# A change to a kernel

A Trainium2 kernel in raw Bass. Each change is traced through the code before it is run; then its result is given, and at the end why.

## The inputs

From the reference program:

~~~python
kernel_name = 'mk_vit_tower_d1_tok_img4096_r4_020dea'
~~~

The reference program's inputs, by name, type and shape:

~~~text
x: float32 [32, 64, 64, 2]
L0_tok_A_abslog: float32 [64, 64]
L0_tok_A_phase: float32 [64, 64]
L0_attn_wq: float32 [1024, 1024]
L0_attn_wk: float32 [1024, 1024]
L0_attn_wv: float32 [1024, 1024]
L0_attn_wo: float32 [1024, 1024]
L0_ffn_qweight: int32 [8, 1024, 32]
L0_ffn_lut4: float32 [1024, 16]
L0_ffn_lut8: float32 [1024, 256]
L0_ffn_bias: float32 [1024]
~~~

## The kernel

This version passes the check below. Parts that the changes do not touch are left out, as marked.

~~~python
from contextlib import ExitStack
import numpy as np
import concourse.bass as bass
import concourse.mybir as mybir
F32, F16, I32, U16 = mybir.dt.float32, mybir.dt.float16, mybir.dt.int32, mybir.dt.uint16
ALU, ACT, AX = mybir.AluOpType, mybir.ActivationFunctionType, mybir.AxisListType
P = 128
IMAGES, T, N = 32, 64, 64
L = 1024
TOKENS = IMAGES * T
TILES = TOKENS // P
IMGS = P // T
HEADS, HD = 32, 32
KT = L // P
HALF = 512
# ... lines 16 to 20 left out
XS, WS = 16.0, 64.0
# ... lines 22 to 25 left out
UNDER_TWO_PI = 6.283185005187988
# ... lines 27 to 33 left out
LUT = 16
# ... lines 35 to 37 left out
TERMS = LUT - 1
# ... lines 39 to 53 left out
def build(nc, a, out):
    ctx = ExitStack()
    with ctx:
# ... lines 57 to 65 left out
        ident = sb("ident", [P, P], F32)
# ... lines 67 to 104 left out
        B = carver()
        scores = B(F32, 2, CH, T)
        o_n = B(F32, L)
        o_t = B(F16, 2, KT, P)
# ... lines 109 to 114 left out
        h_res = rot
# ... lines 116 to 119 left out
        dq_w = B(F32, HALF)
# ... lines 121 to 124 left out
        dq_t = B(F16, 4, 2, P)
        stats, statc = B(F32, 12), B(F32, 12)
        mv, mvc = B(F32, 2), B(F32, 2)
        rstd, rstdc = B(F32, 2), B(F32, 2)
        mx = B(F32, 2, CH)
        inv = B(F32, CH)
        C = carver()
        C(F32, 3 * L)
        bias = C(F32, L)
        SLOTS = 4
        hc = C(F32, SLOTS, L)
        xc_t = C(F16, 2, 2, KT, P)
        xn = C(F32, 2, L)
        wf = weights[:, 0:KT, :, :].rearrange("p k s o -> p (k s o)").rearrange("p (k s t o) -> p k s t o", k=4, s=2, t=DQ_STEPS)
        banks = [ctx.enter_context(nc.psum_tensor(f"bank{i}", [P, HALF], F32)) for i in range(8)]
        G, M = banks[0:3], banks[3:7]
        out_bank = banks[7]
        S = {n: sem(n) for n in (
            "const_loaded ab_loaded c_loaded_0 c_loaded_1 w_loaded_0 w_loaded_1 w_loaded_2 w_loaded_3 table_step turns_ready table_sin logs_ready powers_ready table_ready x_ready gp_ready "
            "q1_ready q2_ready w_mult wt_mult w_ready mixed h0_copied h0_stored_0 h0_stored_1 w_hi w_lo "
            "h_loaded dq_masked dq_termed dq_sum ln_step var_ready rstd_ready xn_ready xt_pe xt_hi xt_lo "
            "q_pe q_scaled q_rotated qt_pe qt_hi qt_lo q_stacked k_pe k_scaled k_rotated kt_pe kt_hi kt_lo k_stacked "
# ... lines 147 to 153 stand in the diff
            def link(self, ins):
                self.n += 1
                ins.then_inc(self.s, 1)
# ... lines 157 to 165 left out
        def _(sp):
            for dst, name in ((abslog, "abslog_t"), (phase, "phase_t"), (mults_s, "c_mults")):
                sp.dma_start(dst, a[name]).then_inc(S["ab_loaded"], 16)
            for dst, name in ((ident[:], "c_ident"), (rot_c[:], "c_rot"), (mask[:], "c_mask"), (shifts[:], "c_shifts")):
                sp.dma_start(dst, a[name]).then_inc(S["const_loaded"], 16)
            def load_piece(m, slot, first=False):
                if not first:
                    sp.wait_ge(S["w_lo"], m - STAGES + 1)
                sp.dma_start(w_stage[:, slot], a["w_t"][m]).then_inc(S[f"w_loaded_{slot}"], 16)
# ... lines 175 to 212 left out
            def turn(t, more, more_ln):
# ... lines 214 to 216 left out
                if not (isinstance(t, int) and t == 0):
                    sp.wait_ge(S["dq_sum"], TERMS * t)
# ... lines 219 to 226 left out
                sp.dma_start(h_res.rearrange("p (a l) -> p a l", a=L1), h0_rows[t]).then_inc(S["res_loaded"], 16)
                if not more:
                    prefetch_c()
                sp.wait_ge(S["dqt_lo"], t + 1)
                if more:
# ... lines 232 to 238 stand in the diff
                sp.dma_start(hc[:, slot], h1_dram[t]).then_inc(S[f"hc_loaded_{slot}"], 16)
            def prefetch_c():
                sp.wait_ge(S["v_pe"], 2 * TILES)
                sp.wait_ge(S["q_stacked"], 16 * 12 * TILES)
                sp.wait_ge(S["k_stacked"], 16 * 12 * TILES)
                for slot in range(SLOTS):
                    load_c(slot, slot)
                sp.wait_ge(S["dq_stored"], 16 * (DQ_STEPS - 1))
                for k in range(4):
                    sp.dma_start(wf[:, k, :, 0:DQ_STEPS - 1], wf_dram[:, 2 * k:2 * k + 2, 0:DQ_STEPS - 1]).then_inc(S["wf_loaded"], 16)
                sp.wait_ge(S["av_pe"], NCH * TILES)
                sp.dma_start(bias, a["bias_rows"]).then_inc(S["bias_loaded"], 16)
# ... lines 251 to 262 left out
            sp.wait_ge(S["h1_stored"], 16 * TILES)
            def four(g, first=False, last=False):
                for slot in range(SLOTS):
                    t = SLOTS * g + slot
                    sp.wait_ge(S["f_out"], 2 * t + 2)
                    sp.dma_start(out[t], hc[:, slot]).then_inc(S[f"out_stored_{slot}"], 16)
                    if slot and not last:
                        sp.wait_ge(S[f"out_stored_{slot - 1}"], 16 * g + 16)
                        load_c(t + 3, slot - 1)
                    elif not slot and not first:
                        sp.wait_ge(S[f"out_stored_{SLOTS - 1}"], 16 * g)
# ... lines 274 to 278 left out
            for slot in range(SLOTS):
                sp.wait_ge(S[f"out_stored_{slot}"], 16 * TILES // SLOTS)
        @block.tensor
        def _(pe):
            def mix(g, par, first=False):
# ... lines 284 to 288 left out
                for h in range(HC):
                    o = banks[2 * par + h // 2][:, (h % 2) * L2:(h % 2 + 1) * L2]
                    nc.tensor.matmul(o, w_pow[:, par, h], q1_pow[:, par, h], start=True, stop=False)
                    last = nc.tensor.matmul(o, w_pow[:, par, h], q2_pow[:, par, h], start=False, stop=True)
                    if h % 2:
                        last.then_inc(S["mixed"], 1)
# ... lines 295 to 299 left out
            def transpose8(src, b0, b1, done):
                for k in range(KT):
                    last = nc.tensor.transpose((b0 if k < 4 else b1)[:, (k % 4) * P:(k % 4 + 1) * P],
                                               src[:, k * P:(k + 1) * P], ident[:])
                    if k % 4 == 3:
                        last.then_inc(done, 1)
            def product(bank, x, w, half, done, part=(0, KT)):
                for k in range(*part):
                    for n, (xp, wp) in enumerate(((0, 0), (0, 1), (1, 0))):
                        last = nc.tensor.matmul(bank[:, :], x[:, xp, k], w(k, wp, half), start=(k == 0 and n == 0),
                                                stop=(k == KT - 1 and n == 2))
                if part[1] == KT:
                    last.then_inc(done, 1)
            def w_of(mat):
                return lambda k, part, half: weights[:, mat * KT + k, part, half * HALF:(half + 1) * HALF]
            FRONT, BACK = (0, KT // 2), (KT // 2, KT)
            Q, K, V, O = (w_of(m) for m in range(4))
            def x_transposes(t):
# ... lines 318 to 323 stand in the diff
                    pe.wait_ge(S["xt_lo"], 2 * u + 2)
                    if att and not (isinstance(t, int) and t == 0):
                        pe.wait_ge(S["h1_ready"], 2 * t - 1)
                    product(G[0], x_t, Q, 0, S["q_pe"], FRONT)
# ... lines 328 to 330 left out
                def score_chunk(c):
                    for b in range(2):
                        if c:
                            pe.wait_ge(S["s_masked"], 16 * t + 4 * c - 2 + 2 * b)
                        for h in range(4):
                            head = c * CH + b * 4 + h
                            last = nc.tensor.matmul(M[b][:, h * P:(h + 1) * P], q3[0:96, head], k3[0:96, head],
                                                    start=True, stop=True)
                        last.then_inc(S["s_pe"], 1)
                def prob_transposes(c):
                    pe.wait_ge(S["s_exp"], 8 * t + 2 * c + 2)
                    for b in range(2):
                        if c:
                            pe.wait_ge(S["pt_lo"], 8 * t + 2 * c - 1 + b)
                        for h in range(4):
                            last = nc.tensor.transpose(M[2 + b][:, h * P:(h + 1) * P], probs[:, c % 2, b * 4 + h], ident[:])
                        last.then_inc(S["pt_pe"], 1)
                def values_chunk(c):
                    pe.wait_ge(S["pt_lo"], 8 * t + 2 * c + 2)
# ... lines 350 to 353 left out
                    for h in range(CH):
# ... lines 355 to 358 left out
                        last = nc.tensor.matmul(o, p_t[:, 1, h], v_hi[:, head], start=False, stop=True)
                    last.then_inc(S["av_pe"], 1)
                if att:
                    if not (isinstance(t, int) and t == 0):
                        pe.wait_ge(S["ot_lo"], 2 * t)
# ... lines 364 to 368 left out
                if qkv:
                    if att:
                        pe.wait_ge(S["h1_ready"], 2 * t)
# ... lines 372 to 378 left out
                if att:
                    pe.wait_ge(S["dqt_lo"], t)
# ... lines 381 to 393 left out
                if qkv:
                    product(G[0], x_t, K, 1, S["k_pe"], BACK)
                    if not att:
                        pe.wait_ge(S["w_lo"], 3 * KT)
                    product(G[1], x_t, V, 0, S["v_pe"], FRONT)
# ... lines 399 to 401 left out
                if qkv:
                    product(G[1], x_t, V, 0, S["v_pe"], BACK)
                if att:
                    values_chunk(3)
                if qkv:
                    pe.wait_ge(S["k_rotated"], 4 * u + 4)
                    if att:
# ... lines 409 to 414 stand in the diff
                        pe.wait_ge(S["qt_lo"], 2 * u + 2)
                    transpose8(o_n, M[0], M[1], S["ot_pe"])
                if qkv:
                    product(G[2], x_t, V, 1, S["v_pe"], BACK)
# ... lines 419 to 435 stand in the diff
            pe.wait_ge(S["xt_lo"], 2)
            pe.wait_ge(S["w_lo"], 2 * KT)
            body(-1, False, True, False)
            x_transposes(1)
            body(0, True, True, True)
            with pe.Fori(1, TILES - 2) as t:
                body(t, True, True, True)
            body(TILES - 2, True, True, False)
# ... lines 444 to 454 stand in the diff
                    t = 2 * g + par
# ... lines 456 to 468 stand in the diff
            pair(TILES // 2 - 1, last=True)
        @block.scalar
        def _(act):
# ... lines 472 to 474 left out
            def sine(name, rows, m, sign):
                nc.scalar.activation(table[rows, :, col(name)], turns[rows, :, m], ACT.Sin,
                                     scale=sign * UNDER_TWO_PI).then_inc(S["table_sin"], 1)
            def cosine(name, rows, m, sign):
                bias_at = half_pi[rows, 0:1] if sign > 0 else half_pi[rows, 1:2]
                nc.scalar.activation(table[rows, :, col(name)], turns_abs[rows, :, m], ACT.Sin, bias=bias_at,
                                     scale=-sign * UNDER_TWO_PI).then_inc(S["table_sin"], 1)
# ... lines 482 to 496 left out
            def piece_hi(g, slot):
                act.wait_ge(S[f"w_loaded_{slot}"], 16 * (g + 1))
                nc.scalar.activation(weights[:, STAGES * g + slot, 0], w_stage[:, slot], ACT.Copy, scale=WS).then_inc(S["w_hi"], 1)
# ... lines 500 to 503 left out
            def four_chunks(g, first=False):
                for k in range(STAGES):
# ... lines 506 to 510 left out
                    for b in range(2):
# ... lines 512 to 518 left out
                        nc.scalar.activation(h0_stage[:, par, 2 * b:2 * b + 2].rearrange("p h l -> p (h l)"),
                                             banks[2 * par + b][:, :], ACT.Copy).then_inc(S["h0_copied"], 1)
# ... lines 521 to 524 left out
            def hi8(dst, b0, b1, ready, done, count, scale):
                for b, bank in enumerate((b0, b1)):
                    act.wait_ge(ready, count + b + 1)
                    nc.scalar.activation(dst[:, 0, 4 * b:4 * b + 4].rearrange("p k t -> p (k t)"), bank[:, :], ACT.Copy,
                                         scale=scale).then_inc(done, 1)
            def scale_half(u, half, bank, ready, done):
                act.wait_ge(ready, 2 * u + half + 1)
                nc.scalar.activation(rot[:, half * HALF:(half + 1) * HALF], bank[:, :], ACT.Copy, scale=rot_c[:, 0:1]).then_inc(done, 1)
            def values_half(u, half, bank):
                act.wait_ge(S["v_pe"], 2 * u + half + 1)
                act.wait_ge(S["av_pe"], NCH * u)
                nc.scalar.activation(v_hi[:, 16 * half:16 * half + 16, 0:HD], bank[:, :].rearrange("p (h d) -> p h d", d=HD),
                                     ACT.Copy, scale=XS / (XS * WS)).then_inc(S["v_hi_ready"], 1)
            def body(t, att, qkv, ln):
                u = t + 1
                def exps(c):
                    act.wait_ge(S["s_sub"], 4 * t + c + 1)
                    if c >= 2:
                        act.wait_ge(S["pt_pe"], 8 * t + 2 * c - 2)
                    else:
                        act.wait_ge(S["pt_pe"], 8 * t)
                    for i in range(IMGS):
                        r = slice(i * T, i * T + T)
                        nc.scalar.activation(probs[r, c % 2, :, i * T:i * T + T], scores[r, c % 2], ACT.Exp,
                                             scale=HD ** -0.5 / (XS * XS)).then_inc(S["s_exp"], 1)
                def p_hi(c):
                    for b in range(2):
                        act.wait_ge(S["pt_pe"], 8 * t + 2 * c + b + 1)
                        if b == 0:
                            act.wait_ge(S["av_pe"], 4 * t + c)
                        nc.scalar.activation(p_t[:, 0, 4 * b:4 * b + 4].rearrange("p k t -> p (k t)"), M[2 + b][:, :],
                                             ACT.Copy, scale=PS).then_inc(S["pt_hi"], 1)
                def dq_terms(v0, v1):
                    if v0 == 0:
                        act.wait_ge(S["lut_loaded"], 16 * t + 16)
                    for v in range(v0, v1):
                        act.wait_ge(S["dq_masked"], LUT * t + v + 1)
                        if v and not (isinstance(t, int) and TERMS * t + v <= 2):
# ... lines 563 to 568 stand in the diff
                    act.wait_ge(S["kt_pe"], 2 * u)
                    if att:
                        act.wait_ge(S["h1_stored"], 16 * t)
                    scale_half(u, 0, G[0], S["q_pe"], S["q_scaled"])
                if att:
                    p_hi(0)
                    exps(1)
                    dq_terms(0, 2)
                if qkv:
                    scale_half(u, 1, G[1], S["q_pe"], S["q_scaled"])
                if att:
                    p_hi(1)
                    dq_terms(2, 4)
                    exps(2)
                    exps(3)
                    dq_terms(4, 6)
                if qkv:
                    act.wait_ge(S["q_stacked"], 16 * 12 * u)
                    hi8(q_t, M[0], M[1], S["qt_pe"], S["qt_hi"], 2 * u, 1.0)
                    if not att:
                        pieces_hi(3 * KT, 3 * KT + KT // 2)
                    scale_half(u, 0, G[2], S["k_pe"], S["k_scaled"])
# ... lines 591 to 602 stand in the diff
                    if not att:
                        pieces_hi(3 * KT + KT // 2, PIECES)
                        act.wait_ge(S["zeros_ready"], 1)
                    values_half(u, 0, G[1])
                if att:
                    dq_terms(12, 14)
                    act.wait_ge(S["wo_pe"], 2 * t)
                    hi8(o_t, M[0], M[1], S["ot_pe"], S["ot_hi"], 2 * t, 1.0)
                    dq_terms(14, 16)
                if qkv:
                    values_half(u, 1, G[2])
# ... lines 614 to 623 stand in the diff
                piece_hi(m // STAGES, m % STAGES)
            body(-1, False, True, False)
            hi8(x_t, M[2], M[3], S["xt_pe"], S["xt_hi"], 2, XS)
            body(0, True, True, True)
            with act.Fori(1, TILES - 2) as t:
                body(t, True, True, True)
            body(TILES - 2, True, True, False)
            body(TILES - 1, True, False, False)
# ... lines 632 to 638 stand in the diff
                    c_turn(2 * g + par, par)
        @block.vector
        def _(dve):
            V = nc.vector
# ... lines 643 to 647 left out
            V.memset(carrier[:], 0.0).then_inc(S["carrier_ready"], 1)
            dve.wait_ge(S["carrier_ready"], 1)
            dve.wait_ge(S["ab_loaded"], 48)
            ph_k, u_turn = g_t1, g_t2
            st.link(V.tensor_scalar(ph_k, phase, 1.0 / TWO_PI, MAGIC, ALU.mult, ALU.add))
            st.link(V.tensor_scalar(ph_k, ph_k, MAGIC, None, ALU.subtract))
            st.link(V.scalar_tensor_tensor(phase, ph_k, -TWO_PI, phase, ALU.mult, ALU.add))
            st.link(V.tensor_scalar(u_turn, phase, 1.0 / TWO_PI, None, ALU.mult))
# ... lines 656 to 658 left out
            V.tensor_tensor(turns, turns, turns_abs, ALU.subtract).then_inc(S["turns_ready"], 1)
            dve.wait_ge(S["turns_ready"], 1)
            V.scalar_tensor_tensor(turns_abs, turns, -1.0, turns, ALU.mult, ALU.max).then_inc(S["turns_ready"], 1)
# ... lines 662 to 665 left out
            def times_powers(first, n, m):
                shape = [P, T, 2, n]
                v = table[:, :, first:first + 2 * n].rearrange("p t (two n) -> p t two n", two=2)
                V.tensor_tensor(v, v, powers[:, :, m].unsqueeze(2).broadcast_to(shape), ALU.mult).then_inc(S["table_ready"], 1)
# ... lines 670 to 677 left out
            V.tensor_tensor(a3(gr), ar, a3(abslog), ALU.mult).then_inc(S["table_step"], 1)
            V.tensor_tensor(a3(g_t2), ai, a3(phase), ALU.mult).then_inc(S["table_step"], 1)
            V.tensor_tensor(a3(gi), ai, a3(abslog), ALU.mult).then_inc(S["table_step"], 1)
            st.n += 3
            st.link(V.tensor_tensor(a3(g_t3), ar, a3(phase), ALU.mult))
            V.tensor_tensor(gr, gr, g_t2, ALU.add).then_inc(S["table_step"], 1)
            st.n += 1
            st.link(V.tensor_tensor(gi, gi, g_t3, ALU.subtract))
            V.scalar_tensor_tensor(gr, gr, 2.0, g_t1, ALU.mult, ALU.mult).then_inc(S["table_step"], 1)
# ... lines 687 to 696 left out
            V.tensor_tensor(gp2, gp2, gp_t, ALU.subtract).then_inc(S["gp_ready"], 1)
# ... lines 698 to 702 left out
            def piece_lo(m, slot):
                dve.wait_ge(S["w_hi"], m + 1)
                V.scalar_tensor_tensor(weights[:, m, 1], w_stage[:, slot], WS, weights[:, m, 0], ALU.mult,
                                       ALU.subtract).then_inc(S["w_lo"], 1)
# ... lines 707 to 709 left out
            def four_chunks(g, first=False):
                for k in range(STAGES):
# ... lines 712 to 718 left out
                    V.tensor_tensor(w4, c_in[:, par, :, 0].unsqueeze(2).broadcast_to(sw), gp1[:, hs].unsqueeze(3).broadcast_to(sw),
                                    ALU.mult).then_inc(S["w_mult"], 1)
                    V.tensor_tensor(q1_pow[:, par].rearrange("p h (a b) -> p h a b", b=L4),
                                    table[:, hs, col("x1")].unsqueeze(3).broadcast_to(sq),
                                    table[:, hs, col("y1")].unsqueeze(2).broadcast_to(sq), ALU.mult).then_inc(S["q1_ready"], 1)
                    dve.wait_ge(S["wt_mult"], n + 1)
                    dve.wait_ge(S["w_mult"], n + 1)
                    V.tensor_tensor(w_pow[:, par], w_pow[:, par], w_tmp[:, par], ALU.add).then_inc(S["w_ready"], 1)
# ... lines 727 to 730 left out
            def lo8(dst, b0, b1, ready, done, count, scale):
                for b, bank in enumerate((b0, b1)):
                    dve.wait_ge(ready, count + b + 1)
                    V.scalar_tensor_tensor(dst[:, 1, 4 * b:4 * b + 4].rearrange("p k t -> p (k t)"), bank[:, :], scale,
                                           dst[:, 0, 4 * b:4 * b + 4].rearrange("p k t -> p (k t)"), ALU.mult,
                                           ALU.subtract).then_inc(done, 1)
            def norm_stats(x, stat, mean_var, t, loaded, step, var):
                dve.wait_ge(*loaded)
                V.bn_stats(stat[:, 0:6], x[:, 0:HALF]).then_inc(step, 1)
                V.bn_stats(stat[:, 6:12], x[:, HALF:L]).then_inc(step, 1)
                wait_ahead(step, 2 * t + 2)
                V.bn_aggr(mean_var, stat).then_inc(var, 1)
            def norm_stats_b(t):
                norm_stats(h_in, stats, mv, t, (S["h_loaded"], 16 * t + 16), S["ln_step"], S["var_ready"])
            def norm_b(t):
                dve.wait_ge(S["rstd_ready"], t + 1)
                V.tensor_scalar(h_in, h_in, mv[:, 0:1], rstd[:, 1:2], ALU.subtract, ALU.mult).then_inc(S["xn_ready"], 1)
            def rotate_half(u, half, bank, ready, done):
                dve.wait_ge(ready, 2 * u + half + 1)
                b = bank[:, :].rearrange("p (d two) -> p two d", two=2)
                o = rot[:, half * HALF:(half + 1) * HALF].rearrange("p (d two) -> p two d", two=2)
                V.scalar_tensor_tensor(o[:, 0], b[:, 1], rot_c[:, 2:3], o[:, 0], ALU.mult, ALU.add).then_inc(done, 1)
                V.scalar_tensor_tensor(o[:, 1], b[:, 0], rot_c[:, 1:2], o[:, 1], ALU.mult, ALU.add).then_inc(done, 1)
            def values_half(u, half, bank):
                dve.wait_ge(S["v_hi_ready"], 2 * u + half + 1)
# ... lines 756 to 761 stand in the diff
                dq = Step(dve, S["dq_step"], DQ, t)
                def masked(c):
                    for b in range(2):
                        dve.wait_ge(S["s_pe"], 8 * t + 2 * c + b + 1)
                        if b == 0:
                            dve.wait_ge(S["s_exp"], 8 * t + 2 * c - 2 if c >= 2 else 8 * t)
                        for i in range(IMGS):
                            r = slice(i * T, i * T + T)
                            src = M[b][r, :].rearrange("p (h s) -> p h s", h=4)[:, :, i * T:i * T + T]
                            V.tensor_tensor(scores[r, c % 2, 4 * b:4 * b + 4], src, mask[r, :].unsqueeze(1).broadcast_to([T, 4, T]),
                                            ALU.add).then_inc(S["s_masked"], 1)
                    dve.wait_ge(S["s_masked"], 16 * t + 4 * c + 4)
                    V.reduce_max(mx[:, c % 2], scores[:, c % 2], AX.X).then_inc(S["s_max"], 1)
                def p_lo(c):
                    for b in range(2):
                        dve.wait_ge(S["pt_hi"], 8 * t + 2 * c + b + 1)
                        V.scalar_tensor_tensor(p_t[:, 1, 4 * b:4 * b + 4].rearrange("p k t -> p (k t)"), M[2 + b][:, :], PS,
                                               p_t[:, 0, 4 * b:4 * b + 4].rearrange("p k t -> p (k t)"), ALU.mult,
                                               ALU.subtract).then_inc(S["pt_lo"], 1)
                def normalise(c):
                    dve.wait_ge(S["av_pe"], 4 * t + c + 1)
                    o = out_bank[:, 0:CH * VW].rearrange("p (h d) -> p h d", d=VW)
                    V.reciprocal(inv.unsqueeze(2), o[:, :, HD:VW]).then_inc(S["av_inv"], 1)
                    dve.wait_ge(S["av_inv"], 4 * t + c + 1)
                    if c == 0:
                        dve.wait_ge(S["ot_pe"], 2 * t)
                    V.tensor_tensor(o_n[:, c * CH * HD:(c + 1) * CH * HD].rearrange("p (h d) -> p h d", d=HD), o[:, :, 0:HD],
                                    inv.unsqueeze(2).broadcast_to([P, CH, HD]), ALU.mult).then_inc(S["o_ready"], 1)
                def dq_index():
                    dve.wait_ge(S["dq_loaded"], 16 * t + 16)
                    dve.wait_ge(S["dqt_pe"], t)
                    dve.wait_ge(S["dq_termed"], LUT * t)
                    d4 = dq_planes.rearrange("p w (a k) -> p w a k", a=PLANES)
                    s4 = [P, WORDS, 4]
                    for pl in range(PLANES):
                        V.tensor_tensor(d4[:, :, pl], dq_words[:, pl].unsqueeze(2).broadcast_to(s4),
                                        shifts[:, 4 * pl:4 * pl + 4].unsqueeze(1).broadcast_to(s4),
                                        ALU.logical_shift_right).then_inc(S["dq_step"], 1)
                    dq.n += PLANES
                    dve.wait_ge(S["dq_step"], t * DQ + dq.n)
                    dq.link(V.tensor_scalar(dq_planes, dq_planes, 0x11111111, None, ALU.bitwise_and))
                def dq_nibbles():
                    full = [P, WORDS, PLANES * 4]
                    dq.link(V.tensor_tensor(dq_planes, dq_planes, shifts[:, 16:32].unsqueeze(1).broadcast_to(full),
                                            ALU.logical_shift_left))
                    d4 = dq_planes.rearrange("p w (a k) -> p w a k", a=PLANES)
                    dq.link(V.tensor_tensor(d4[:, :, 0:2], d4[:, :, 0:2], d4[:, :, 2:4], ALU.bitwise_or))
                    dq.link(V.tensor_tensor(d4[:, :, 0], d4[:, :, 0], d4[:, :, 1], ALU.bitwise_or))
                    full = [P, WORDS, 8, 4]
                    codes = dq_w.bitcast(I32)
                    dq.link(V.tensor_tensor(codes.rearrange("p (w m k) -> p w m k", m=8, k=4),
                                            d4[:, :, 0].unsqueeze(2).broadcast_to(full),
                                            shifts[:, 32:40].unsqueeze(1).unsqueeze(3).broadcast_to(full),
                                            ALU.logical_shift_right))
                    dq.link(V.tensor_scalar(codes, codes, 15, None, ALU.bitwise_and))
                    dq.link(V.tensor_copy(dq_idx, codes))
                def dq_masks(v0, v1):
                    if v0:
# ... lines 820 to 825 stand in the diff
                    masked(1)
                if qkv:
                    rotate_half(u, 0, G[0], S["q_scaled"], S["q_rotated"])
                if att:
                    dq_nibbles()
                    dq_masks(0, 4)
                    p_lo(0)
                    masked(2)
                if qkv:
                    rotate_half(u, 1, G[1], S["q_scaled"], S["q_rotated"])
                if att:
                    normalise(0)
                    masked(3)
                    p_lo(1)
                if ln:
                    norm_stats_b(t + 2)
                if att:
                    dq_masks(4, 8)
                if qkv:
                    lo8(q_t, M[0], M[1], S["qt_hi"], S["qt_lo"], 2 * u, 1.0)
                    if not att:
                        pieces_lo(3 * KT, 3 * KT + KT // 2)
                    rotate_half(u, 0, G[2], S["k_scaled"], S["k_rotated"])
                if att:
                    normalise(1)
                    p_lo(2)
                if ln:
                    norm_b(t + 2)
                if att:
                    dq_masks(8, 12)
                if qkv:
                    rotate_half(u, 1, G[0], S["k_scaled"], S["k_rotated"])
# ... lines 858 to 865 stand in the diff
                        pieces_lo(3 * KT + KT // 2, PIECES)
                    values_half(u, 0, G[1])
                if att:
                    lo8(o_t, M[0], M[1], S["ot_hi"], S["ot_lo"], 2 * t, 1.0)
                if qkv:
                    values_half(u, 1, G[2])
# ... lines 872 to 885 stand in the diff
            lo8(x_t, M[2], M[3], S["xt_hi"], S["xt_lo"], 0, XS)
            pieces_lo(2 * KT, 3 * KT)
            norm_stats_b(1)
            norm_b(1)
            body(-1, False, True, False)
            lo8(x_t, M[2], M[3], S["xt_hi"], S["xt_lo"], 2, XS)
            body(0, True, True, True)
            with dve.Fori(1, TILES - 2) as t:
# ... lines 894 to 919 stand in the diff
                    sum_half(t, slot, 0)
# ... lines 921 to 927 stand in the diff
            four(TILES // SLOTS - 1, last=True)
        @block.gpsimd
        def _(pool):
            Gp = nc.gpsimd
            full = [P, T, JM]
            pool.wait_ge(S["ab_loaded"], 48)
            Gp.tensor_tensor(powers, abslog.unsqueeze(2).broadcast_to(full), mults_s.unsqueeze(1).broadcast_to(full),
                             ALU.mult).then_inc(S["logs_ready"], 1)
# ... lines 936 to 939 left out
            Gp.tensor_tensor(x12, x12, powers[:, :, XC].unsqueeze(2).broadcast_to(shape), ALU.mult).then_inc(S["x_ready"], 1)
# ... lines 941 to 943 left out
            def chunk(g, par, first=False):
# ... lines 945 to 950 left out
                Gp.tensor_tensor(w_tmp[:, par].rearrange("p h (a b) -> p h a b", b=IMAGES),
                                 c_in[:, par, :, 1].unsqueeze(2).broadcast_to(sw),
                                 gp2[:, hs].unsqueeze(3).broadcast_to(sw), ALU.mult).then_inc(S["wt_mult"], 1)
                if not first:
                    pool.wait_ge(S["mixed"], 2 * (n - 1))
                Gp.tensor_tensor(q2_pow[:, par].rearrange("p h (a b) -> p h a b", b=L4),
                                 table[:, hs, col("x2")].unsqueeze(3).broadcast_to(sq),
                                 table[:, hs, col("y2")].unsqueeze(2).broadcast_to(sq), ALU.mult).then_inc(S["q2_ready"], 1)
# ... lines 959 to 963 left out
            def inv_std(t, var, mean_var, r, done, step=None):
                pool.wait_ge(var, t + 1)
                Gp.tensor_tensor(r[:, 0:1], mean_var[:, 1:2], eps[:], ALU.add).then_inc(step, 1)
                pool.wait_ge(step, t + 1)
                Gp.tensor_tensor(r[:, 1:2], r[:, 0:1], minus_half[:], ALU.pow).then_inc(done, 1)
            eps_b, eps_c = S["eps_b"], S["eps_c"]
            def body(t, att, ln):
                def dq_adds(v0, v1):
                    for v in range(v0, v1):
                        pool.wait_ge(S["dq_termed"], LUT * t + v + 1)
                        if v > 1:
                            pool.wait_ge(S["dq_sum"], TERMS * t + v - 1)
                        Gp.tensor_tensor(dq_w, dq_w, dq_term[:, v % 2], ALU.add).then_inc(S["dq_sum"], 1)
                def less_max(c):
                    pool.wait_ge(S["s_max"], 4 * t + c + 1)
                    Gp.tensor_tensor(scores[:, c % 2], scores[:, c % 2], mx[:, c % 2].unsqueeze(2).broadcast_to([P, CH, T]),
                                     ALU.subtract).then_inc(S["s_sub"], 1)
                if att:
                    less_max(0)
                    less_max(1)
                    dq_adds(1, 2)
                    less_max(2)
                    dq_adds(2, 4)
# ... lines 987 to 992 stand in the diff
            for par in range(2):
                pool.wait_ge(S[f"h0_stored_{par}"], 16 * CHUNKS // 2)
            pool.wait_ge(S["w_ready"], CHUNKS)
# ... lines 996 to 998 left out
            inv_std(1, S["var_ready"], mv, rstd, S["rstd_ready"], eps_b)
            body(0, True, True)
            with pool.Fori(1, TILES - 2) as t:
# ... lines 1002 to 1008 stand in the diff
           L0_ffn_lut4, L0_ffn_lut8, L0_ffn_bias):
    import concourse.bacc as bacc
    from concourse.bass_utils import run_bass_kernel_spmd
# ... lines 1012 to 1032 left out
~~~

## The check

Each version is built for the chip and then run in the instruction-level simulator with its race detector on. The run must end, and the outputs must be finite and agree with the reference within bounds. A version can fail by a data race, a semaphore race, a deadlock, NaN or inf, wrong values, a read of memory that it has not written, or a refusal by the build. The simulator fills memory that was never written with NaN and refuses most reads of bytes that still belong to an earlier tile. The race detector takes semaphore waits and drains, with what follows from them, as order. Queue order serves between TensorE's matmuls and transposes, except in the row-tile case below; on another engine it does not order a compute instruction's write after an earlier compute instruction's read, whatever the distance. It also counts as data races, when nothing orders them, two engines on one PSUM bank and 32-partition quadrant, reads included; two matmuls from different row tiles of one tiling mode into one bank and quadrant; and two Pool instructions in which different Q7 cores both read or both write the same 16 partitions, the cores being counted from each operand's start partition. A wait on an engine's compute instruction covers its earlier compute instructions. Most reads of SBUF or PSUM bytes last written under another tensor's name are refused, padding included.

## Change 1, to the kernel above

~~~diff
--- before.py
+++ after.py
@@ -147,7 +147,7 @@
             "v_pe v_hi_ready v_lo_ready s_pe s_masked s_max s_sub s_exp pt_pe pt_hi pt_lo av_pe av_inv o_ready "
             "ot_pe ot_hi ot_lo wo_pe h1_ready res_loaded h1_stored zeros_ready "
             "dq_loaded lut_loaded lut_ready dq_step dqt_pe dqt_hi dqt_lo dq_stored "
-            "wf_loaded eps_b eps_c carrier_ready bias_loaded hc_loaded_0 hc_loaded_1 hc_loaded_2 hc_loaded_3 cln_step cvar_ready crstd_ready cxn_ready cb_ready cxt_pe cxt_hi cxt_lo f_pe f_out out_stored_0 out_stored_1 out_stored_2 out_stored_3").split()}
+            "wf_loaded wf_last_loaded eps_b eps_c carrier_ready bias_loaded hc_loaded_0 hc_loaded_1 hc_loaded_2 hc_loaded_3 cln_step cvar_ready crstd_ready cxn_ready cb_ready cxt_pe cxt_hi cxt_lo f_pe f_out out_stored_0 out_stored_1 out_stored_2 out_stored_3").split()}
         class Step:
             def __init__(self, engine, s, per_turn=0, turn=0):
                 self.engine, self.s, self.per, self.turn, self.n = engine, s, per_turn, turn, 0
@@ -232,7 +232,7 @@
                     sp.dma_start(wf_dram[:, :, t, :], dq_t.rearrange("p k s o -> p (k s) o")).then_inc(S["dq_stored"], 16)
                 else:
                     sp.dma_start(wf[:, :, :, t, :].rearrange("p k s o -> p (k s) o"),
-                                 dq_t.rearrange("p k s o -> p (k s) o")).then_inc(S["wf_loaded"], 16)
+                                 dq_t.rearrange("p k s o -> p (k s) o")).then_inc(S["wf_last_loaded"], 16)
                 sp.wait_ge(S["h1_ready"], 2 * t + 2)
                 sp.dma_start(h1_dram[t], h_res).then_inc(S["h1_stored"], 16)
             def load_c(t, slot):
@@ -318,6 +318,11 @@
                 pe.wait_ge(S["xn_ready"], t + 1)
                 pe.wait_ge(S["kt_lo"], 2 * t)
                 transpose8(h_in, M[2], M[3], S["xt_pe"])
+            def weight_transposes(t):
+                pe.wait_ge(S["dq_sum"], TERMS * (t + 1))
+                for k in range(4):
+                    last = nc.tensor.transpose(out_bank[:, k * P:(k + 1) * P], dq_w[:, k * P:(k + 1) * P], ident[:])
+                last.then_inc(S["dqt_pe"], 1)
             def body(t, att, qkv, ln):
                 u = t + 1
                 if qkv:
@@ -409,6 +414,10 @@
                         pe.wait_ge(S["pt_lo"], 8 * t + 8)
                     transpose8(rot, M[2], M[3], S["kt_pe"])
                     product(G[2], x_t, V, 1, S["v_pe"], FRONT)
+                if att and not qkv:
+                    pe.wait_ge(S["cxn_ready"], 1)
+                    pe.wait_ge(S["pt_lo"], 8 * t + 8)
+                    transpose8(xn[:, 0], M[2], M[3], S["cxt_pe"])
                 if att:
                     pe.wait_ge(S["o_ready"], 4 * t + 4)
                     if qkv:
@@ -419,17 +428,17 @@
                 if ln:
                     x_transposes(t + 2)
                 if att:
-                    pe.wait_ge(S["dq_sum"], TERMS * (t + 1))
-                    for k in range(4):
-                        last = nc.tensor.transpose(out_bank[:, k * P:(k + 1) * P], dq_w[:, k * P:(k + 1) * P], ident[:])
-                    last.then_inc(S["dqt_pe"], 1)
                     if isinstance(t, int) and t == 0:
                         pe.wait_ge(S["w_lo"], PIECES)
                     pe.wait_ge(S["ot_lo"], 2 * t + 2)
                     if qkv:
                         pe.wait_ge(S["v_lo_ready"], 2 * u + 1)
                     product(G[0], o_t, O, 0, S["wo_pe"])
+                    if qkv:
+                        weight_transposes(t)
                     product(G[1], o_t, O, 1, S["wo_pe"])
+                    if not qkv:
+                        weight_transposes(t)
             pe.wait_ge(S["xn_ready"], 1)
             pe.wait_ge(S["h0_copied"], 2 * CHUNKS)
             transpose8(h_in, M[2], M[3], S["xt_pe"])
@@ -444,11 +453,10 @@
             body(TILES - 1, True, False, False)
             def wf_of(k, part, half):
                 return wf[:, k % 4, part, :, :].rearrange("p (o h) c -> p o h c", h=2)[:, half * 4:half * 4 + 4, k // 4]
-            F_BANKS = ((G[0], G[1]), (G[2], M[2]))
-            def c_transposes(t, par, wait=True):
+            F_BANKS = ((G[2], M[2]), (G[0], G[1]))
+            def c_transposes(t, par):
                 pe.wait_ge(S["cxn_ready"], t + 1)
-                if wait:
-                    pe.wait_ge(S["cxt_lo"], 2 * t)
+                pe.wait_ge(S["cxt_lo"], 2 * t)
                 transpose8(xn[:, par], M[0], M[1], S["cxt_pe"])
             def pair(g, first=False, last=False):
                 for par in range(2):
@@ -456,13 +464,15 @@
                     pe.wait_ge(S["cxt_lo"], 2 * t + 2)
                     if not first:
                         pe.wait_ge(S["f_out"], 2 * t - 2)
+                    elif par:
+                        pe.wait_ge(S["h1_ready"], 2 * TILES)
                     product(F_BANKS[par][0], xc_t[:, par], wf_of, 0, S["f_pe"])
                     if not last or par == 0:
                         c_transposes(t + 1, 1 - par)
+                    if first and par == 0:
+                        pe.wait_ge(S["wf_last_loaded"], 16)
                     product(F_BANKS[par][1], xc_t[:, par], wf_of, 1, S["f_pe"])
-            c_transposes(0, 0, wait=False)
-            pe.wait_ge(S["wf_loaded"], 16 * 5)
-            pe.wait_ge(S["h1_ready"], 2 * TILES)
+            pe.wait_ge(S["wf_loaded"], 16 * 4)
             pair(0, first=True)
             with pe.Fori(1, TILES // 2 - 1) as g:
                 pair(g)
@@ -563,6 +573,30 @@
                             act.wait_ge(S["dq_sum"], TERMS * t + max(v - 2, 0))
                         nc.scalar.activation(dq_term[:, v % 2] if v else dq_w, dq_mask[:, v % 4], ACT.Copy,
                                              scale=dq_lut[:, v:v + 1]).then_inc(S["dq_termed"], 1)
+                def dq_hi():
+                    act.wait_ge(S["dqt_pe"], t + 1)
+                    act.wait_ge(S["dq_stored"], 16 * t)
+                    nc.scalar.activation(dq_t[:, :, 0], out_bank[:, :].rearrange("p (k o) -> p k o", k=4), ACT.Copy,
+                                         scale=WS).then_inc(S["dqt_hi"], 1)
+                if not qkv:
+                    exps(0)
+                    exps(1)
+                    p_hi(0)
+                    dq_terms(0, 2)
+                    exps(2)
+                    p_hi(1)
+                    dq_terms(2, 4)
+                    exps(3)
+                    p_hi(2)
+                    dq_terms(4, 6)
+                    p_hi(3)
+                    hi8(xc_t[:, 0], M[2], M[3], S["cxt_pe"], S["cxt_hi"], 0, XS)
+                    dq_terms(6, 8)
+                    act.wait_ge(S["wo_pe"], 2 * t)
+                    hi8(o_t, M[0], M[1], S["ot_pe"], S["ot_hi"], 2 * t, 1.0)
+                    dq_terms(8, 16)
+                    dq_hi()
+                    return
                 if att:
                     exps(0)
                 if qkv:
@@ -591,12 +625,11 @@
                 if att:
                     dq_terms(6, 8)
                     p_hi(2)
-                    dq_terms(8, 10)
                 if qkv:
                     scale_half(u, 1, G[0], S["k_pe"], S["k_scaled"])
                 if att:
                     p_hi(3)
-                    dq_terms(10, 12)
+                    dq_terms(8, 12)
                 if qkv:
                     act.wait_ge(S["k_stacked"], 16 * 12 * u)
                     hi8(k_t, M[2], M[3], S["kt_pe"], S["kt_hi"], 2 * u, 1.0)
@@ -614,10 +647,7 @@
                 if ln:
                     hi8(x_t, M[2], M[3], S["xt_pe"], S["xt_hi"], 2 * t + 4, XS)
                 if att:
-                    act.wait_ge(S["dqt_pe"], t + 1)
-                    act.wait_ge(S["dq_stored"], 16 * t)
-                    nc.scalar.activation(dq_t[:, :, 0], out_bank[:, :].rearrange("p (k o) -> p k o", k=4), ACT.Copy,
-                                         scale=WS).then_inc(S["dqt_hi"], 1)
+                    dq_hi()
             act.wait_ge(S["const_loaded"], 64)
             hi8(x_t, M[2], M[3], S["xt_pe"], S["xt_hi"], 0, XS)
             for m in range(2 * KT + 1, 3 * KT):
@@ -632,7 +662,6 @@
             def c_turn(t, par):
                 act.wait_ge(S["f_pe"], 2 * t - 2) if not (isinstance(t, int) and t < 2) else None
                 hi8(xc_t[:, par], M[0], M[1], S["cxt_pe"], S["cxt_hi"], 2 * t, XS)
-            c_turn(0, 0)
             c_turn(1, 1)
             with act.Fori(1, TILES // 2) as g:
                 for par in range(2):
@@ -756,6 +785,17 @@
                 hs = slice(16 * half, 16 * half + 16)
                 V.scalar_tensor_tensor(v_lo[:, hs, 0:HD], bank[:, :].rearrange("p (h d) -> p h d", d=HD), XS / (XS * WS),
                                        v_hi[:, hs, 0:HD], ALU.mult, ALU.subtract).then_inc(S["v_lo_ready"], 1)
+            def stats_c(t, g, slot):
+                norm_stats(hc[:, slot], statc, mvc, t, (S[f"hc_loaded_{slot}"], 16 * g + 16), S["cln_step"], S["cvar_ready"])
+            def norm_c(t, slot, first=False):
+                if not first:
+                    dve.wait_ge(S["cxt_pe"], 2 * t - 2)
+                dve.wait_ge(S["crstd_ready"], t + 1)
+                V.tensor_scalar(xn[:, slot % 2], hc[:, slot], mvc[:, 0:1], rstdc[:, 1:2], ALU.subtract,
+                                ALU.mult).then_inc(S["cxn_ready"], 1)
+            def bias_c(t, slot):
+                dve.wait_ge(S["cxn_ready"], t + 1)
+                V.tensor_tensor(hc[:, slot], hc[:, slot], bias, ALU.add).then_inc(S["cb_ready"], 1)
             DQ = PLANES + 7
             def body(t, att, qkv, ln):
                 u = t + 1
@@ -820,6 +860,44 @@
                         dve.wait_ge(S["dq_termed"], LUT * t + v0)
                     for v in range(v0, v1):
                         V.tensor_scalar(dq_mask[:, v % 4], dq_idx, float(v), None, ALU.is_equal).then_inc(S["dq_masked"], 1)
+                def dq_lo():
+                    dve.wait_ge(S["dqt_hi"], t + 1)
+                    V.scalar_tensor_tensor(dq_t[:, :, 1], out_bank[:, :].rearrange("p (k o) -> p k o", k=4), WS, dq_t[:, :, 0],
+                                           ALU.mult, ALU.subtract).then_inc(S["dqt_lo"], 1)
+                def residual(half):
+                    dve.wait_ge(S["wo_pe"], 2 * t + half + 1)
+                    r = h_res[:, half * HALF:(half + 1) * HALF]
+                    V.scalar_tensor_tensor(r, (G[0], G[1])[half][:, :], 1.0 / (XS * WS), r, ALU.mult, ALU.add).then_inc(S["h1_ready"], 1)
+                if not qkv:
+                    masked(0)
+                    dq_index()
+                    masked(1)
+                    dq_nibbles()
+                    dq_masks(0, 4)
+                    masked(2)
+                    p_lo(0)
+                    masked(3)
+                    normalise(0)
+                    p_lo(1)
+                    stats_c(0, 0, 0)
+                    normalise(1)
+                    dq_masks(4, 8)
+                    p_lo(2)
+                    norm_c(0, 0, first=True)
+                    normalise(2)
+                    p_lo(3)
+                    normalise(3)
+                    lo8(xc_t[:, 0], M[2], M[3], S["cxt_hi"], S["cxt_lo"], 0, XS)
+                    dq_masks(8, 12)
+                    lo8(o_t, M[0], M[1], S["ot_hi"], S["ot_lo"], 2 * t, 1.0)
+                    dq_masks(12, 16)
+                    dve.wait_ge(S["bias_loaded"], 16)
+                    bias_c(0, 0)
+                    dve.wait_ge(S["res_loaded"], 16 * t + 16)
+                    residual(0)
+                    residual(1)
+                    dq_lo()
+                    return
                 if att:
                     masked(0)
                     dq_index()
@@ -858,8 +936,8 @@
                 if att:
                     normalise(2)
                     p_lo(3)
+                    normalise(3)
                     dq_masks(12, 16)
-                    normalise(3)
                 if qkv:
                     lo8(k_t, M[2], M[3], S["kt_hi"], S["kt_lo"], 2 * u, 1.0)
                     if not att:
@@ -872,14 +950,10 @@
                 if ln:
                     lo8(x_t, M[2], M[3], S["xt_hi"], S["xt_lo"], 2 * t + 4, XS)
                 if att:
-                    dve.wait_ge(S["dqt_hi"], t + 1)
-                    V.scalar_tensor_tensor(dq_t[:, :, 1], out_bank[:, :].rearrange("p (k o) -> p k o", k=4), WS, dq_t[:, :, 0],
-                                           ALU.mult, ALU.subtract).then_inc(S["dqt_lo"], 1)
                     dve.wait_ge(S["res_loaded"], 16 * t + 16)
-                    for half, bank in enumerate((G[0], G[1])):
-                        dve.wait_ge(S["wo_pe"], 2 * t + half + 1)
-                        r = h_res[:, half * HALF:(half + 1) * HALF]
-                        V.scalar_tensor_tensor(r, bank[:, :], 1.0 / (XS * WS), r, ALU.mult, ALU.add).then_inc(S["h1_ready"], 1)
+                    residual(0)
+                    dq_lo()
+                    residual(1)
             dve.wait_ge(S["const_loaded"], 64)
             norm_stats_b(0)
             norm_b(0)
@@ -894,26 +968,16 @@
                 body(t, True, True, True)
             body(TILES - 2, True, True, False)
             body(TILES - 1, True, False, False)
-            def norm_c(t, g, slot, first=False):
-                if not first:
-                    dve.wait_ge(S["cxt_pe"], 2 * t - 2)
-                norm_stats(hc[:, slot], statc, mvc, t, (S[f"hc_loaded_{slot}"], 16 * g + 16), S["cln_step"], S["cvar_ready"])
-                dve.wait_ge(S["crstd_ready"], t + 1)
-                V.tensor_scalar(xn[:, slot % 2], hc[:, slot], mvc[:, 0:1], rstdc[:, 1:2], ALU.subtract,
-                                ALU.mult).then_inc(S["cxn_ready"], 1)
-                dve.wait_ge(S["cxn_ready"], t + 1)
-                V.tensor_tensor(hc[:, slot], hc[:, slot], bias, ALU.add).then_inc(S["cb_ready"], 1)
             def sum_half(t, slot, half):
                 if half == 0:
                     dve.wait_ge(S["cb_ready"], t + 1)
                 dve.wait_ge(S["f_pe"], 2 * t + half + 1)
                 r = hc[:, slot, half * HALF:(half + 1) * HALF]
-                bank = ((G[0], G[1]), (G[2], M[2]))[slot % 2][half]
+                bank = ((G[2], M[2]), (G[0], G[1]))[slot % 2][half]
                 V.scalar_tensor_tensor(r, bank[:, :], 1.0 / (XS * WS), r, ALU.mult, ALU.add).then_inc(S["f_out"], 1)
-            dve.wait_ge(S["bias_loaded"], 16)
-            norm_c(0, 0, 0, True)
-            norm_c(1, 0, 1, True)
-            lo8(xc_t[:, 0], M[0], M[1], S["cxt_hi"], S["cxt_lo"], 0, XS)
+            stats_c(1, 0, 1)
+            norm_c(1, 1, first=True)
+            bias_c(1, 1)
             def four(g, last=False):
                 for slot in range(SLOTS):
                     t = SLOTS * g + slot
@@ -921,7 +985,9 @@
                     if not last or slot < SLOTS - 1:
                         lo8(xc_t[:, 1 - slot % 2], M[0], M[1], S["cxt_hi"], S["cxt_lo"], 2 * t + 2, XS)
                     if not last or slot < SLOTS - 2:
-                        norm_c(t + 2, g + (slot + 2) // SLOTS, (slot + 2) % SLOTS)
+                        stats_c(t + 2, g + (slot + 2) // SLOTS, (slot + 2) % SLOTS)
+                        norm_c(t + 2, (slot + 2) % SLOTS)
+                        bias_c(t + 2, (slot + 2) % SLOTS)
                     sum_half(t, slot, 1)
             with dve.Fori(0, TILES // SLOTS - 1) as g:
                 four(g)
@@ -987,6 +1053,8 @@
                     less_max(3)
                 if ln:
                     inv_std(t + 2, S["var_ready"], mv, rstd, S["rstd_ready"], eps_b)
+                elif isinstance(t, int) and t == TILES - 1:
+                    inv_std(0, S["cvar_ready"], mvc, rstdc, S["crstd_ready"], eps_c)
                 if att:
                     dq_adds(4, LUT)
             inv_std(0, S["var_ready"], mv, rstd, S["rstd_ready"], eps_b)
@@ -1002,7 +1070,6 @@
                 body(t, True, True)
             body(TILES - 2, True, False)
             body(TILES - 1, True, False)
-            inv_std(0, S["cvar_ready"], mvc, rstdc, S["crstd_ready"], eps_c)
             with pool.Fori(1, TILES) as t:
                 inv_std(t, S["cvar_ready"], mvc, rstdc, S["crstd_ready"], eps_c)
 def kernel(x, L0_tok_A_abslog, L0_tok_A_phase, L0_attn_wq, L0_attn_wk, L0_attn_wv, L0_attn_wo, L0_ffn_qweight,
~~~

### Trace

1. Hunks in order.
   - Semaphore `wf_last_loaded` is added; the last turn's `wf` DMA increments it instead of `wf_loaded`.
   - PE: `weight_transposes` becomes a function. It runs after `product(G[0])` with qkv, and after both O products in the last turn.
   - PE: the last turn gains a transpose of `xn[:, 0]` into M[2], M[3].
   - PE: `F_BANKS` is swapped, and the start waits are split.
   - ACT: `dq_hi`, a separate order for the last turn, `dq_terms(8, 12)` merged, `c_turn(0, 0)` removed.
   - DVE: `stats_c`/`norm_c`/`bias_c` split, `dq_lo`, `residual`, a separate last turn, `normalise(3)` before `dq_masks(12, 16)`, swapped sum banks.
   - Pool: `inv_std(0, cvar)` moves into body(15), after `less_max(3)`.

2. Weight load counts. TILES = 16. `prefetch_c` issues four `wf_loaded` DMAs, giving 64, and PE waits `16 * 4`. The last DMA alone gives `wf_last_loaded` 16. Each semaphore now has one group, and each wait needs its full sum. Does half 0 read step 15 early? `wf_of` splits the step axis by "(o h)" with h=2 and takes `half * 4:half * 4 + 4`: half 0 uses steps 0..7, half 1 uses 8..15. Step 15 is needed only by half 1, whose product follows `pe.wait_ge(S["wf_last_loaded"], 16)`. Closed.

3. Middle turn, t=5, u=6. PE does G[0], waits `dq_sum` 90, transposes into out_bank, then does G[1]. out_bank was last read by `normalise(3)`, covered by `o_ready` 24. G[1] was read by `values_half(u, 0)`, covered by `v_lo_ready` 13. DVE does `residual(0)` on `wo_pe` 11, then `dq_lo` on `dqt_hi` 6, then `residual(1)` on `wo_pe` 12. ACT's `dq_hi` needs `dqt_pe` 6, which does not depend on `residual`. The next body's G[0] wait, `2 * t - 1` = 11 for t=6, is met by `residual(0)`. No cycle.

4. Mask order in that turn. ACT's `dq_terms(8, 12)` now follows `p_hi(3)`. DVE supplies masks 8..11 earlier, after `dq_termed` +8 from `dq_terms(6, 8)`. DVE then does `p_lo(3)` and `normalise(3)`, whose values chunk precedes the K transposes on PE, and masks 12..15 wait for +12. That arrives after `p_hi(3)`, which needs nothing from masks 12..15. Closes.

5. Last turn, t=15, first half. DVE: masked 0, 1, masks 0..3, masked(2), p_lo(0), masked(3), normalise(0), p_lo(1). ACT: exps 0, 1, p_hi(0), terms 0..1, exps(2), p_hi(1), terms 2..3, exps(3). masked(2) needs `s_exp` 122 from exps(0); masked(3) needs 124 from exps(1). Pool's `dq_adds(1, 2)` before `less_max(2)` needs term 1, which ACT does before exps(2). `dq_adds(2, 4)` before `less_max(3)` needs terms 2 and 3, before exps(3). These agree.

6. Can masked(2) ahead of p_lo(0) block? It needs `score_chunk(2)`. If PE queued that after `values_chunk(0)` or `prob_transposes(1)`, which wait on p_lo(0), there would be a cycle. The call order is in left-out lines and cannot be settled. The earlier order already had masked(3) before p_lo(1), so score 3 was ahead of values 1; a like arrangement for chunk 2 is plausible. A residual risk stays.

7. Last turn, second half. `stats_c(0)` waits for `hc_loaded_0`; SP issues it in `prefetch_c`, whose preceding waits (`v_pe` 32, stacks) concern finished turns. `norm_c(0)` waits for `crstd_ready` 1; Pool reaches it after `less_max(3)`, fed by masked(3), earlier on DVE. `dq_masks(4, 8)` needs terms 0..3, done. PE runs values_chunk(3), then waits `cxn_ready` 1 and `pt_lo` 128, and transposes. ACT's hi8 on `xc_t` follows p_hi(3), and DVE's lo8 follows normalise(3). Masks 8..11 need terms 6..7, which ACT does after that hi8 and before hi8 of `o_t`. Masks 12..15 need terms 8..11, available. Bias waits only for `av_pe` 64. `dq_sum` 240 then frees the weight transposes, `dq_hi` and `dq_lo`. No cycle in the printed lines.

8. PSUM in that turn. M[2], M[3] are rewritten after `pt_lo` 128, which covers p_lo, and p_lo itself waited for p_hi. M[0], M[1] take the o transposes after `o_ready` 64, behind all masked reads in DVE order; a wait covers earlier instructions.

9. C phase banks. Tile 0 uses G[2] and M[2]. G[2]'s last reader is `values_half(15, 1)` in body 14, earlier on DVE than `cxt_lo` 2. M[2]'s last reader is lo8 of `xc_t`, also covered by `cxt_lo` 2. `c_transposes(1, 1)` writes M[0], M[1], whose lo8 of `o_t` was covered by `ot_lo` 32 before the O products. Tile 1 uses G[0], G[1] after `h1_ready` 32. For t=2, `f_out` 2 covers both reads of tile 0; for t=15, `f_out` 28 covers tile 13. `sum_half` has the same bank swap.

10. Norm split. statc for t=1 is rewritten after crstd 1, which implies bn_aggr was read out. mvc for t=1 is rewritten after `bias_c(0)` waited `cxn_ready` 1; so is rstdc through `cvar_ready` 2. For t=2, xn[:, 0] waits `cxt_pe` 2. c_turn(2) waits `f_pe` 2 before rewriting xc_t[:, 0]. ACT's count stays right without `c_turn(0, 0)`: body 15 supplies `cxt_hi` 1 and 2.

11. Overlap of carvers. C places bias at 12–16 KiB, hc at 16–32, xc_t at 32–40, xn at 40–48. B's scores, o_n, o_t fill 0–12. `xn[:, 0]` and `xc_t[:, 0]` are now written while dq buffers live, and `xc_t[:, 1]` may be written before the last `dq_t` DMA finishes. Does either alias a live B buffer? The sizes are in left-out lines. The former code wrote xn and xc_t[:, 0] with no wait on that DMA or on `h1_stored`, so those areas hold neither dq_t nor h_res. The rest cannot be derived; a hazard is possible, not shown.

12. Forecast. No printed line gives a certain fault: counts, banks and last-turn order close. The riskiest new access is the mid-turn `xn[:, 0]` write and its transpose into M[2], M[3]; the PSUM side closes by `pe.wait_ge(S["pt_lo"], 8 * t + 8)`. Aliasing as a data race ranks next, then a cycle at masked(2). The forecast is a pass.

Verdict before the run: it passes the check (chance of passing: 66 in 100).

### Result

The version passed the check.

## Why change 1 passed

A near version deadlocked:

~~~text
DeadlockException: Deadlock detected!
simulate(): machine quiescent with 17 timeline(s) still parked — deadlock:
  core 0 I-2342: parked on SemWait { wait: SyncWait { sync_type: semaphore, id: 162, ant_name: Some("pt_lo"), wait_mode: sem_ge_imm, wait_value: Some(126), wait_reg: None }, receive_overhead_ns: 12 }
  core 0 I-3596: parked on SemWait { wait: SyncWait { sync_type: semaphore, id: 158, ant_name: Some("s_sub"), wait_mode: sem_ge_imm, wait_value: Some(64), wait_reg: None }, receive_overhead_ns: 4 }
[cut]
~~~

From that version to this one:

~~~diff
--- before.py
+++ after.py
@@ -586,6 +586,6 @@
                     exps(2)
                     p_hi(1)
+                    dq_terms(2, 4)
                     exps(3)
-                    dq_terms(2, 4)
                     p_hi(2)
                     dq_terms(4, 6)
~~~

The change gives the last turn its own ScalarE order, and that order is the easiest place to break. Pool runs `less_max(2)`, `dq_adds(2, 4)`, `less_max(3)`. With t=15, `dq_adds(2, 4)` waits for `dq_termed` 243 and 244, which `dq_terms(2, 4)` produces. `exps(3)` waits for `s_sub` 64, which `less_max(3)` produces. So `dq_terms(2, 4)` must precede `exps(3)` on ScalarE, and the passing version places it right after `p_hi(1)`.

The near version had the two the other way round. ScalarE stopped at `exps(3)`, and the terms that Pool needed stood behind it. The message shows `s_sub` parked at 64, which is that wait. `pt_lo` at 126 is likely `values_chunk(2)`: 120 + 4 + 2. It needs `p_lo(2)`, hence `p_hi(2)`, also behind `exps(3)`. The one moved line is the whole difference.

The deciding rule comes from the code: each engine here meets its own waits in program order, so the crossed queues form a cycle. The Trainium skill's PSUM page likewise calls the ScalarE and GpSimd queues strict FIFO. The passing order was simulated only; a chip run is not run.

The trace in hindsight. The forecast was right. Step 5 decided it: it noted that `dq_adds(2, 4)` before `less_max(3)` needs terms 2 and 3, done before `exps(3)`, which is exactly the relation that the near version broke. Its values 122 and 124 recount correctly.

Step 7 has one false phrase: "Bias waits only for `av_pe` 64". On the same queue that load also follows the `dq_stored` wait and those for `v_pe`, `q_stacked` and `k_stacked`; the conclusion survives.

Step 6 rested on left-out call order for the score chunks, and step 11 on left-out buffer sizes. The result settles both for the simulator: masked(2) ahead of p_lo(0) makes no cycle, and no aliasing race was reported.

To carry over. When a change reorders one engine's queue by hand, take each wait in it and check that everything the producing engine must finish first, including other work queued ahead there, is fed by lines that stand earlier in the reordered queue.
